# A change to a kernel

A Trainium2 kernel in Tile. Each change is traced through the code before it is run; then its result is given, and at the end why.

## The inputs

From the reference program:

~~~python
kernel_name = 'mk_gnn_resnorm_d2_gnn_r8_989f23'
~~~

The reference program's inputs, by name, type and shape:

~~~text
x: float32 [12500, 64]
src: int32 [400000]
dst: int32 [400000]
edge_attr_64: float32 [400000, 64]
L0_gnn_W1_l: float32 [64, 64]
L0_gnn_b1_l: float32 [64]
L0_gnn_W1_r: float32 [64, 64]
L0_gnn_W2_l: float32 [64, 64]
L0_gnn_b2_l: float32 [64]
L0_gnn_W2_r: float32 [64, 64]
L1_gnn_Wq: float32 [64, 64]
L1_gnn_bq: float32 [64]
L1_gnn_Wk: float32 [64, 64]
L1_gnn_bk: float32 [64]
L1_gnn_We: float32 [64, 64]
L1_gnn_be: float32 [64]
L1_gnn_Wv: float32 [64, 64]
L1_gnn_bv: float32 [64]
~~~

## The kernel

This version passes the check below. Parts that the changes do not touch are left out, as marked.

~~~python
from contextlib import ExitStack
import numpy as np
import concourse.bass as bass
import concourse.tile as tile
from concourse import mybir
from concourse._compat import with_exitstack
from concourse.bass import ds
from concourse.masks import make_identity
F32 = mybir.dt.float32
F16 = mybir.dt.float16
BF16 = mybir.dt.bfloat16
F8 = mybir.dt.float8e4
I32 = mybir.dt.int32
AF = mybir.ActivationFunctionType
ALU = mybir.AluOpType
AX = mybir.AxisListType
ET = mybir.EngineType
PSUM = bass.MemoryType.PSUM
DRAM = bass.MemoryType.DRAM
P = 128
D = 64
H = 4
DH = D // H
TPG = 25
WIN = 256
WIN_LOG2 = 8
NBB = 7
EPS = 1e-5
N_NODES = 12500
N_EDGES = 400000
NB = -(-N_NODES // P)
NT = N_EDGES // P
B1 = 44
B2 = 60
START = 3000
XB = 14
AHEAD = 400
DMAX = 5
LOWS = 8
F1 = D + 1
HEAD = 625
OVER = 375
ROWS = NT + 40
QUARTERS = [(s, min(25, NB - s)) for s in range(0, NB, 25)]
PLAN = 5
SG = 125
CUT = (12, 13)
SPAN = ((0.87, 8.0), (0.94, 8.0))
TT = 5
GW = 52
MARGIN = 1600
BACK = 256
UNIT = 16.0
HOTS = (10, 10)
WINS = (4, 3)
def edges_before(d):
    return N_EDGES * (min(d, N_NODES) / N_NODES) ** 0.5
def windows_of(block):
    best, cut = [0.0] + [1e30] * P, [None] * (P + 1)
    for a in range(P):
        for n in range(1, min(DMAX, P - a) + 1):
            m = edges_before(block * P + a + n) - edges_before(block * P + a)
            t = int(-(-(m + 5 * m ** 0.5 + 2) // P))
            cost = t * (263 + 25.5 * n)
            if best[a] + cost < best[a + n]:
                best[a + n], cut[a + n] = best[a] + cost, (a, n, t)
    found, a = [], P
    while a:
        found.append(cut[a])
        a = cut[a][0]
    return found[::-1]
class Plan:
    def __init__(self, b0, b1):
        self.blocks, pieces = [], []
        for b in range(b0, b1):
            of_block = []
            for a, n, t in windows_of(b):
                of_block.append((a, n, len(pieces), t))
                pieces += [(b * P + a, j) for j in range(t)]
            self.blocks.append(of_block)
        self.batches = []
        for q in range(0, len(pieces), P):
            part = pieces[q:q + P]
            lo = max(0, int(edges_before(part[0][0]) // P) - 16)
            hi = min(NT, int(edges_before(part[-1][0]) // P) + 17)
            head = hi + max(j for _, j in part) < HEAD
            assert head or max(lo - 1, 0) >= OVER
            self.batches.append((lo, hi - lo, any(j for _, j in part), head))
        pieces += [(N_NODES, 0)] * (-len(pieces) % P)
        self.table = np.array([[d, d * NB, 0, j, j + 1] for d, j in pieces], np.float32)
        self.table = self.table.reshape(-1, P, PLAN).transpose(1, 0, 2)
PLANS = Plan(0, B1), Plan(B1, B2)
PLAN_TABLE = np.ascontiguousarray(np.concatenate([p.table for p in PLANS], axis=1))
def first_group(block):
    return int((edges_before(block * P) - MARGIN) // (TT * P))
@with_exitstack
def tile_gnn(ctx: ExitStack, tc, x, src, dst, edge, W1l, b1l, W1r, W2l, b2l, W2r,
             Wq, bq, Wk, bk, We, be, Wv, bv, plan, out):
    nc = tc.nc
    N, E = N_NODES, N_EDGES
    assert x.shape[0] == N and src.shape[0] == E
    TS = sum(CUT)
    ES = TS * P
    assert E == SG * ES
    NP = NB * P
    TMAX = max(CUT)
# ... lines 107 to 112 left out
    G0 = first_group(B1)
    NG = NT // TT - G0
    BASE = B1 * P - BACK
    NACC = NP - BASE + GW
    dram = ctx.enter_context(tc.tile_pool(name="dram", bufs=1, space=DRAM))
    kv_tab = dram.tile([NP, 2 * D], F32, name="kv_tab")
    q_tab = dram.tile([NP + P, 3 * D], BF16, name="q_tab")
    x1_tab = dram.tile([P, NB, D], F32, name="x1_tab")
    h_tab = dram.tile([P, NB, D], F32, name="h_tab")
    t1_tab = dram.tile([NP, 3 * F1], BF16, name="t1_tab")
    t2_tab = dram.tile([NP, 3 * F1], BF16, name="t2_tab")
    head_tab = dram.tile([HEAD, 2, P], F32, name="head_tab")
    tail_tab = dram.tile([ROWS - OVER, 2, P], F32, name="tail_tab")
    f_tab = dram.tile([NT], F32, name="f_tab")
    f2_tab = dram.tile([2 * SG], F32, name="f2_tab")
    f5_tab = dram.tile([NT // TT], F32, name="f5_tab")
    a_tabs = [dram.tile([P, NB * P], F8, name=f"a_tab{b}") for b in range(B1)]
    fast = ctx.enter_context(ExitStack())
    const = fast.enter_context(tc.tile_pool(name="const", bufs=1))
    ends = fast.enter_context(tc.tile_pool(name="ends", bufs=8))
    def rows(table, b, nb):
        return table[b * P:(b + nb) * P, :].rearrange("(b p) d -> p b d", p=P)
    ident = const.tile([P, P], F32, name="ident")
    make_identity(nc, ident)
    iota = const.tile([P, P], F32, name="iota")
    nc.gpsimd.iota(iota, pattern=[[1, P]], base=0, channel_multiplier=0, allow_small_or_imprecise_dtypes=True)
    part = const.tile([P, 1], F32, name="part")
    nc.gpsimd.iota(part, pattern=[[0, 1]], base=0, channel_multiplier=1, allow_small_or_imprecise_dtypes=True)
    ones = const.tile([3, P], BF16, name="ones")
    nc.vector.memset(ones, 1.0)
    ones_col = const.tile([P, 1], F32, name="ones_col")
    nc.vector.memset(ones_col, 1.0)
    eps = const.tile([P, 1], F32, name="eps")
    nc.vector.memset(eps, EPS)
    w1 = const.tile([D + 1, 2, D], F32, name="w1")
    w2 = const.tile([D + 1, 2, D], F32, name="w2")
    wkvq = const.tile([D + 1, 3 * D], F32, name="wkvq")
    we2 = const.tile([P, P], F32, name="we2")
    be8 = const.tile([3, 8, D], BF16, name="be8")
    nc.vector.memset(we2, 0.0)
    startb = const.tile([P, SG, 2], F32, name="startb")
    start_i = const.tile([1, SG, 2], I32, name="start_i")
    rec = const.tile([P, NB], F32, name="rec")
    cnt = const.tile([P, NB], F32, name="cnt")
    raw = const.tile([P, NB], F32, name="raw")
    bad = const.tile([P, 32], F32, name="bad")
    nc.vector.memset(bad, 0.0)
    bad_i = const.tile([1, 1], I32, name="bad_i")
    def gather_rows(to, table, idx):
        nc.gpsimd.indirect_dma_start(out=to, out_offset=None, in_=table,
                                     in_offset=bass.IndirectOffsetOnAxis(ap=idx, axis=0))
    def layer_norm(work, y, nb, to, most):
        def per_row(a):
            return a[:, :nb].rearrange("p (b o) -> p b o", o=1).to_broadcast([P, nb, D])
        m = work.tile([P, most], F32, name="ln_m")
# ... lines 168 to 170 left out
        sq = work.tile([P, most, D], F32, name="ln_sq", bufs=1)
        nc.scalar.activation(sq[:, :nb, :], y, AF.Square)
        v = work.tile([P, most], F32, name="ln_v")
# ... lines 174 to 177 left out
    def per_node(r, b, nb):
        return r[:, b:b + nb].rearrange("p (b o) -> p b o", o=1).to_broadcast([P, nb, D])
    def together(*streams):
        going = [[gen, total, part, 0.0] for gen, total, part in streams]
        while going:
            first = min(going, key=lambda g: g[2][0] + g[3] / g[1] * (g[2][1] - g[2][0]))
            cost = next(first[0], None)
            if cost is None:
                going.remove(first)
            else:
                first[3] += cost
    sage = fast.enter_context(ExitStack())
    big = sage.enter_context(tc.tile_pool(name="big", bufs=1))
    node = sage.enter_context(tc.tile_pool(name="node", bufs=2))
    ps = sage.enter_context(tc.tile_pool(name="ps", bufs=1, space=PSUM))
    def misc():
        return ps.tile([P, 512], F32, name="misc", bufs=2)
    def first_destinations():
        firsts_i = prep.tile([SG, TS], I32, name="firsts_i")
        nc.sync.dma_start(firsts_i, dst.rearrange("(g t e) -> g t e", t=TS, e=P)[:, :, 0])
        firsts = prep.tile([SG, TS], F32, name="firsts")
        nc.vector.tensor_copy(firsts, firsts_i)
        nc.sync.dma_start(f_tab.rearrange("(g t) -> g t", t=TS), firsts)
        f5 = prep.tile([SG, TS // TT], F32, name="f5")
        nc.vector.tensor_copy(f5, firsts.rearrange("g (a t) -> g a t", t=TT)[:, :, 0])
        nc.sync.dma_start(f5_tab.rearrange("(g t) -> g t", t=TS // TT), f5)
        f2 = prep.tile([SG, 2], F32, name="f2")
# ... lines 205 to 207 left out
    def edges_table(k):
        size = 2 * TT * P
        at = k // HEAD % 2 * 4 * size
        by_tile = space[:SG, at:at + 4 * size].bitcast(I32).rearrange("g (i t e) -> g i t e", t=TT, e=P)
        s_k, d_k = by_tile[:, 0, :, :], by_tile[:, 1, :, :]
        for to, ends in ((s_k, src), (d_k, dst)):
            nc.sync.dma_start(to, ends[k * P:(k + HEAD) * P].rearrange("(g t e) -> g t e", t=TT, e=P))
        e_k = space[:SG, at + 2 * size:at + 4 * size].bitcast(F32).rearrange("g (t k e) -> g t k e", k=2, e=P)
        hi = e_k[:, :, 1, :].bitcast(I32)
        nc.vector.tensor_scalar(hi, s_k, 7, None, op0=ALU.arith_shift_right)
        nc.vector.tensor_scalar(s_k, s_k, P - 1, None, op0=ALU.bitwise_and)
        nc.vector.scalar_tensor_tensor(e_k[:, :, 0, :], d_k, float(NB), hi, op0=ALU.mult, op1=ALU.add)
        nc.scalar.copy(e_k[:, :, 1, :], s_k)
        if k == 0:
            nc.sync.dma_start(head_tab.rearrange("(g t) k e -> g t k e", t=TT), e_k)
        a = max(k, OVER)
        nc.sync.dma_start(tail_tab[a - OVER:k + HEAD - OVER].rearrange("(g t) k e -> g t k e", t=TT), e_k[(a - k) // TT:])
    def weights():
        ws = prep.tile([D, 8, D], F32, name="ws")
        for i, w in enumerate((W1l, W1r, W2l, W2r, Wk, Wv, Wq, We)):
            nc.scalar.dma_start(ws[:, i, :], w)
        for row, b in ((w1[D:D + 1, 1, :], b1l), (w2[D:D + 1, 1, :], b2l), (wkvq[D:D + 1, 0:D], bk),
                       (wkvq[D:D + 1, D:2 * D], bv), (wkvq[D:D + 1, 2 * D:], bq)):
            nc.scalar.dma_start(row, b.rearrange("(o d) -> o d", o=1))
        be_f = prep.tile([1, D], F32, name="be_f")
        nc.scalar.dma_start(be_f, be.rearrange("(o d) -> o d", o=1))
        be_b = prep.tile([1, 3, D], BF16, name="be_b")
        nc.vector.tensor_copy(be_b[:, 0, :], be_f)
        nc.vector.tensor_tensor(be_f, be_f, be_b[:, 0, :], ALU.subtract)
        nc.vector.tensor_copy(be_b[:, 1, :], be_f)
        nc.vector.tensor_tensor(be_b[:, 2, :], be_f, be_b[:, 1, :], ALU.subtract)
        be_3 = prep.tile([3, D], BF16, name="be_3")
        for i in range(3):
            nc.scalar.dma_start(be_3[i:i + 1, :], be_b[:, i, :])
        nc.vector.tensor_copy(be8, be_3.rearrange("k (o d) -> k o d", o=1).to_broadcast([3, 8, D]))
        wt = misc().rearrange("p (k d) -> p k d", k=8)[:D]
        for i in range(8):
            nc.tensor.transpose(wt[:, i, :], ws[:, i, :], ident[:D, :D])
        for i, to in enumerate((w1[:D, 0, :], w1[:D, 1, :], w2[:D, 0, :], w2[:D, 1, :], wkvq[:D, 0:D],
                                wkvq[:D, D:2 * D], wkvq[:D, 2 * D:], we2[:D, :D])):
            nc.vector.tensor_copy(to, wt[:, i, :])
        nc.vector.tensor_copy(we2[D:, D:], wt[:, 7, :])
    def with_ones(tile):
        nc.vector.memset(tile[:, :, D:D + 1], 1.0)
        for i in (1, 2):
            nc.vector.memset(tile[:, :, i * F1 + D:i * F1 + F1], 0.0)
        return tile
    space = big.tile([P, NB * 3 * F1], BF16, name="feats2")
    feats2 = space.rearrange("p (b k) -> p b k", b=NB)
    iota16 = big.tile([P, NB * DMAX], F16, name="iota16")
    nc.gpsimd.iota(iota16, pattern=[[1, NB * DMAX]], base=0, channel_multiplier=0,
                   allow_small_or_imprecise_dtypes=True)
    iota_l = big.tile([P, P, LOWS], BF16, name="iota_l")
    nc.vector.tensor_copy(iota_l, iota.rearrange("p (l o) -> p l o", o=1).to_broadcast([P, P, LOWS]))
    iota_w = big.tile([P, GW, TT], BF16, name="iota_w")
    nc.vector.tensor_copy(iota_w, iota[:, :GW].rearrange("p (w o) -> p w o", o=1).to_broadcast([P, GW, TT]))
    plan_sb = big.tile([P, PLAN_TABLE.shape[1], PLAN], F32, name="plan_sb")
    nc.sync.dma_start(plan_sb, plan)
    acc = big.tile([F1, NACC], F32, name="acc")
    start5 = big.tile([P, NG], F32, name="start5")
    at5 = big.tile([1, NG], I32, name="at5")
    def group_starts():
        nc.sync.dma_start(startb, f2_tab.rearrange("(o n) -> o n", o=1).to_broadcast([P, 2 * SG]))
        nc.vector.tensor_copy(start_i, startb[0:1, :, :])
        nc.sync.dma_start(start5, f5_tab[G0:].rearrange("(o n) -> o n", o=1).to_broadcast([P, NG]))
        nc.vector.tensor_scalar(at5, start5[0:1, :], float(BASE), 0.0, op0=ALU.subtract, op1=ALU.max)
        nc.vector.tensor_reduce(bad[0:1, 5:6], start5[0:1, :], AX.X, ALU.min)
        nc.vector.tensor_scalar(bad[0:1, 5:6], bad[0:1, 5:6], float(BASE), None, op0=ALU.is_lt)
    def pieces_of(pl, b, k):
        lo, n, more, head = pl.batches[b]
        table, base = (head_tab, 0) if head else (tail_tab, OVER)
        first = work.tile([P, 160], F32, name="first")
        nc.sync.dma_start(first[:, :n], f_tab[lo:lo + n].rearrange("(o n) -> o n", o=1).to_broadcast([P, n]))
        count = work.tile([P, 1], F32, name="count")
        nc.vector.tensor_scalar(first[:, :n], first[:, :n], plan_sb[:, k, 0:1], None, op0=ALU.is_lt, op1=ALU.add,
                                accum_out=count)
        nc.vector.tensor_scalar(count, count, float(lo - 1 - base), 0.0, op0=ALU.add, op1=ALU.max)
        idx = work.tile([P, 3], I32, name="idx")
        nc.vector.tensor_scalar(idx, plan_sb[:, k, 2:5], count, None, op0=ALU.add)
        tables = [work.tile([P, 2, P], F32, name=f"rows{i}", bufs=1 if i == 0 else 2) for i in range(not more, 3)]
        for i, to in enumerate(tables):
            i += not more
            gather_rows(to.rearrange("p k e -> p (k e)"), table.rearrange("t k e -> t (k e)"), idx[:, i:i + 1])
        at = work.tile([P, 1], F32, name="at")
        nc.vector.tensor_scalar(first[:, :P], tables[0][:, 0, :], plan_sb[:, k, 1:2], None,
                                op0=ALU.is_lt, op1=ALU.add, accum_out=at)
        past = work.tile([P, P], I32, name="past")
        nc.vector.tensor_scalar(past, iota, at, None, op0=ALU.is_lt)
        for i in range(2):
            nc.vector.copy_predicated(tables[-2][:, i, :], past, tables[-1][:, i, :])
        nc.vector.tensor_scalar(tables[-2][:, 0, :], tables[-2][:, 0, :], plan_sb[:, k, 1:2], None, op0=ALU.subtract)
        turned = misc()[:, :2 * P].rearrange("p (k e) -> p k e", k=2)
        for i in range(2):
            nc.tensor.transpose(turned[:, i, :], tables[-2][:, i, :], ident)
        place = work.tile([P, P], F32, name="place", bufs=3)
        nc.scalar.copy(place, turned[:, 0, :])
        low = work.tile([P, P], BF16, name="low_bits", bufs=3)
        nc.scalar.copy(low, turned[:, 1, :])
        return place, low
    def cost_of(window):
        return window[3] * (263 + 25.5 * window[1])
    def build(pl, b0, k0, keep, products):
        columns = [pieces_of(pl, 0, k0), pieces_of(pl, 1, k0 + 1)]
        before = None
        for b, of_block in enumerate(pl.blocks):
            A = work.tile([P, NB, P], F8, name="A", bufs=2)
            whole, done = sum(map(cost_of, of_block)), 0.0
            for window in of_block:
                a, n, q0, t = window
                with tc.high_priority(offset=AHEAD):
                    win = pw.tile([P, 512], F32, name="win", bufs=WINS[not keep])[:, :NB * n]
                    for j in range(t):
                        batch, col = divmod(q0 + j, P)
                        if col == 0 and batch + 2 < len(pl.batches):
                            columns.append(pieces_of(pl, batch + 2, k0 + batch + 2))
                        place, bits = columns[batch]
                        if col % LOWS == 0:
                            low = work.tile([P, P, LOWS], BF16, name="low")
                            nc.vector.tensor_tensor(
                                low, iota_l, bits[:, col:col + LOWS].rearrange("p (o c) -> p o c", o=1)
                                .to_broadcast([P, P, LOWS]), ALU.is_equal)
                        hot = side.tile([P, NB * DMAX], BF16, name="hot", bufs=HOTS[not keep])[:, :NB * n]
                        nc.vector.tensor_scalar(hot, iota16[:, :NB * n], place[:, col:col + 1], None, op0=ALU.is_equal)
                        nc.tensor.matmul(win, low[:, :, col % LOWS], hot, start=(j == 0), stop=(j == t - 1))
                    nc.scalar.mul(A[:, :, a:a + n], win.rearrange("p (d b) -> p b d", b=NB), UNIT, saturate=True)
                done += cost_of(window)
                if before:
                    before(done / whole)
                    while keep and kept and done / whole >= kept[0][0]:
                        keep(b - 1, last, *kept.pop(0)[1])
                yield cost_of(window)
            before = products.begin(b0 + b, A)
            last, kept = A, [(i / 4, q) for i, q in enumerate(QUARTERS)]
        before(1.0)
        while keep and kept:
            keep(b, last, *kept.pop(0)[1])
    def edges_of(g, n):
        s_t = node.tile([P, n, TT], I32, name="s_t")
        d_t = node.tile([P, n, TT], BF16, name="d_t")
        for ends in (src, dst):
            by_tile = node.tile([P, P], I32, name="by_tile", bufs=1)[:n * TT, :]
            a = (G0 + g) * TT
            nc.sync.dma_start(by_tile, ends.rearrange("(t e) -> t e", e=P)[a:a + n * TT, :])
            by_f = node.tile([P, P], F32, name="by_f", bufs=1)[:n * TT, :]
            nc.scalar.copy(by_f, by_tile)
            turned = misc()[:, :n * TT]
            nc.tensor.transpose(turned, by_f, ident[:n * TT, :n * TT])
            turned = turned.rearrange("p (g t) -> p g t", t=TT)
            if ends is src:
                nc.scalar.copy(s_t, turned)
            else:
                nc.vector.tensor_tensor(
                    d_t, turned,
                    start5[:, g:g + n].rearrange("p (g o) -> p g o", o=1).to_broadcast([P, n, TT]), ALU.subtract)
        return g, s_t, d_t
    def sum_up(g, table, ends):
        g0, s_t, d_t = ends
        msg = work.tile([P, TT, 3 * F1], BF16, name="msg", bufs=4)
        for t in range(TT):
            gather_rows(msg[:, t, :], table, s_t[:, g - g0, t:t + 1])
        hot = work.tile([P, GW, TT], BF16, name="t_hot")
        nc.vector.tensor_tensor(hot, iota_w, d_t[:, g - g0:g - g0 + 1, :].to_broadcast([P, GW, TT]), ALU.is_equal)
        sums = ps.tile([P, GW], F32, name="sums")[:F1, :]
        for t in range(TT):
            for i in range(3):
                nc.tensor.matmul(sums, msg[:, t, i * F1:(i + 1) * F1], hot[:, :, t],
                                 start=(t + i == 0), stop=(t == TT - 1 and i == 2))
        at = nc.values_load(at5[0:1, g:g + 1], engines=[ET.DVE], min_val=0, max_val=NP - BASE,
                            skip_runtime_bounds_check_because="a node, from BASE")
        into = acc[:, ds(at, GW)]
        nc.vector.tensor_tensor(into, into, sums, ALU.add)
    def gathered(block, table, then, engine, first_ends=None):
        todo = [(b, min(4, NB - b)) for b in range(block, NB, 4)]
        g0 = first_group(block) - G0
        ends = [first_ends or edges_of(g0, min(25, NG - g0))]
        engine.memset(acc, 0.0)
        for g in range(g0, NG):
            if (g - g0) % 25 == 5 and g + 20 < NG:
                ends.append(edges_of(g + 20, min(25, NG - g - 20)))
            sum_up(g, table, ends[(g - g0) // 25])
            yield 1
            done = (g + 1 + G0) * TT * P - MARGIN
            while todo and (g == NG - 1 or edges_before((todo[0][0] + todo[0][1]) * P) < min(done, N_EDGES - MARGIN)):
                of_gathered(*todo.pop(0), then)
    def parts(y, to, left=None):
        nb = y.shape[1]
        if left is None:
            left = node.tile([P, 4, D], F32, name="left")[:, :nb, :]
        nc.scalar.copy(to[:, :, 0, :], y)
        nc.vector.tensor_tensor(left, y, to[:, :, 0, :], ALU.subtract)
        nc.scalar.copy(to[:, :, 1, :], left)
        nc.vector.tensor_tensor(to[:, :, 2, :], left, to[:, :, 1, :], ALU.subtract)
    turned_rows = [big.tile([D + 1, 4 * P], F32, name=f"turned{i}") for i in range(2)]
# ... lines 401 to 403 left out
    def to_columns(a, nb, to=None):
        turned = misc()[:D, :]
        for i in range(nb):
            nc.tensor.transpose(turned[:, i * P:(i + 1) * P], a[:, i, :], ident)
        if to is None:
            to = turned_rows[turn[0] % 2]
            turn[0] += 1
        nc.scalar.copy(to[:D, :nb * P], turned[:, :nb * P])
        return to
    def by_part(a):
        return a.rearrange("p b (k d) -> p b k d", k=3)[:, :, :, :D]
    def load_x(to, b, nb):
        full = min(nb, N // P - b)
        if full:
            nc.sync.dma_start(to[:, :full, :], rows(x, b, full))
        if full < nb:
            nc.vector.memset(to[:, full, :], 0.0)
            nc.sync.dma_start(to[:N % P, full, :], x[N - N % P:, :])
    def left_right(b, nb, sums, unit, own, w):
        mean = node.tile([P, 4, D], F32, name="mean", bufs=1)[:, :nb, :]
        nc.vector.scalar_tensor_tensor(mean, sums[:, :, :D], 1.0 / unit, per_node(rec, b, nb), op0=ALU.mult, op1=ALU.mult)
        left = to_columns(mean, nb, node.tile([D, 4 * P], F32, name="left_columns", bufs=1))
        right = to_columns(own, nb)
        both = misc().rearrange("p (b d) -> p b d", d=D)[:, :nb, :]
        for i in range(nb):
            nc.tensor.matmul(both[:, i, :], right[:, i * P:(i + 1) * P], w[:, 1, :], start=True, stop=False)
            nc.tensor.matmul(both[:, i, :], left[:, i * P:(i + 1) * P], w[:D, 0, :], start=False, stop=True)
        return both
    def first_features():
        x_all = space[:, :2 * NB * D].bitcast(F32).rearrange("p (b d) -> p b d", d=D)
        left = space[:, 2 * NB * D:2 * (NB + 3 * XB) * D].bitcast(F32).rearrange("p (i b d) -> p i b d", b=XB, d=D)
        for b in range(0, NB, XB):
            load_x(x_all[:, b:b + XB, :], b, XB)
        for i, b in enumerate(range(0, NB, XB)):
            to = feats1[:, b:b + XB, :]
            parts(x_all[:, b:b + XB, :], by_part(to), left[:, i % 3, :, :])
            nc.sync.dma_start(rows(t1_tab, b, XB), to)
    def first_layer(b, nb, sums, unit):
        x_b = node.tile([P, 4, D], F32, name="x_b", bufs=3)[:, :nb, :]
# ... lines 443 to 447 left out
        h = node.tile([P, 4, D], F32, name="h")[:, :nb, :]
# ... lines 449 to 453 left out
    def second_layer(b, nb, sums, unit):
        x_b = node.tile([P, 4, D], F32, name="x_b", bufs=3)[:, :nb, :]
        load_x(x_b, b, nb)
        h = node.tile([P, 4, D], F32, name="h")[:, :nb, :]
# ... lines 458 to 460 left out
        y = node2.tile([P, 4, D], F32, name="y")[:, :nb, :]
        nc.vector.tensor_tensor(y, both, x_b, ALU.add)
        o = node2.tile([P, 4, D], F32, name="o")[:, :nb, :]
# ... lines 464 to 466 left out
        kv = node2.tile([P, 4, 2 * D], F32, name="kv")[:, :nb, :]
        q = node2.tile([P, 4, D], F32, name="q")[:, :nb, :]
        qp = node2.tile([P, 4, 3, D], BF16, name="qp")[:, :nb, :, :]
        for i in range(0, nb, 2):
            n = min(2, nb - i)
            kvq = misc()[:, :6 * D].rearrange("p (b d) -> p b d", d=3 * D)
            for j in range(n):
# ... lines 474 to 478 left out
        nc.sync.dma_start(rows(q_tab, b, nb), qp.rearrange("p b k d -> p b (k d)"))
    def of_gathered(b, nb, then):
        sums = misc()[:, :4 * F1].rearrange("p (b d) -> p b d", d=F1)[:, :nb, :]
        for i in range(nb):
            a = (b + i) * P - BASE
            nc.tensor.transpose(sums[:, i, :], acc[:, a:a + P], ident[:F1, :F1])
        then(b, nb, sums, 1.0)
    class Products:
        def __init__(self, feats, then):
            self.feats, self.then, self.aggs, self.sums = feats, then, {}, {}
        def begin(self, b, A, s0=0):
            if b // 2 not in self.aggs:
                self.aggs[b // 2] = pw.tile([P, 2, 3 * F1], F32, name="agg", bufs=5 - WINS[self.then is second_layer]), []
            agg, there = self.aggs[b // 2]
            done = [0]
            def up_to(part):
                while done[0] < part * A.shape[1]:
                    s = s0 + done[0]
                    nc.tensor.matmul(agg[:, b % 2, :], A[:, done[0], :], self.feats[:, s, :],
                                     start=(s == 0), stop=(s == NB - 1))
                    done[0] += 1
                    if s == NB - 1:
                        there.append(b)
                        if len(there) == 2:
                            self.collect(b - b % 2, agg)
            return up_to
        def collect(self, b, agg):
            if b // 4 not in self.sums:
                self.sums[b // 4] = node.tile([P, 4, F1], F32, name="sums4"), []
            sums, there = self.sums[b // 4]
            nc.vector.tensor_reduce(sums[:, b % 4:b % 4 + 2, :], agg.rearrange("p b (k d) -> p b d k", k=3),
                                    AX.X, ALU.add)
            there.append(b)
            if len(there) == 2:
                self.then(b - b % 4, 4, sums, UNIT)
    def again(products):
        for b in range(B1):
            for s, n in QUARTERS:
                A = side.tile([P, QUARTERS[0][1], P], F8, name="A2", bufs=5)[:, :n, :]
                nc.sync.dma_start(A, a_tabs[b].rearrange("p (s d) -> p s d", d=P)[:, s:s + n, :])
                products.begin(b, A, s)(1.0)
                yield 1
    def keep(b, A, s, n):
        nc.sync.dma_start(a_tabs[b][:, s * P:(s + n) * P], A[:, s:s + n, :].rearrange("p b d -> p (b d)"))
    def whole_cost(pl):
        return sum(cost_of(w) for b in pl.blocks for w in b)
    work = sage.enter_context(tc.tile_pool(name="work", bufs=2))
    with tc.tile_pool(name="side1", bufs=1) as side, tc.tile_pool(name="prep", bufs=1) as prep, \
            tc.tile_pool(name="pw1", bufs=1, space=PSUM) as pw:
        feats1 = with_ones(side.tile([P, NB, 3 * F1], BF16, name="feats1"))
        with tc.high_priority(offset=START):
            first_destinations()
            edges_table(0)
            group_starts()
            ends1 = edges_of(0, 25)
            first_features()
        none = prep.tile([ROWS - NT, 2, P], F32, name="none")
        nc.gpsimd.memset(none, float(NB * NP))
        nc.sync.dma_start(tail_tab[NT - OVER:], none)
        for k in range(HEAD, NT, HEAD):
            edges_table(k)
        with_ones(feats2)
        weights()
        together((build(PLANS[0], 0, 0, keep, Products(feats1, first_layer)), whole_cost(PLANS[0]), (0, 1)),
                 (gathered(B1, t1_tab, first_layer, nc.gpsimd, ends1), NG, (0, 1)))
    total = node.tile([P, 1], F32, name="total")
# ... lines 545 to 548 left out
    for col, block in ((3, B1), (4, B2)):
        e = first_group(block) * TT * P - 1
        last_d = node.tile([1, 1], I32, name="last_d")
        nc.sync.dma_start(last_d, dst[e:e + 1].rearrange("(o e) -> o e", o=1))
        nc.vector.tensor_scalar(bad[0:1, col:col + 1], last_d, float(block * P), None, op0=ALU.is_ge)
    zero = node.tile([P, 3 * D], BF16, name="zero", bufs=1)
    nc.vector.memset(zero, 0.0)
    nc.sync.dma_start(q_tab[NP:, :], zero)
    products = Products(feats2, second_layer)
    side = sage.enter_context(tc.tile_pool(name="side2", bufs=1))
    node2 = sage.enter_context(tc.tile_pool(name="node2", bufs=2))
    pw = sage.enter_context(tc.tile_pool(name="pw2", bufs=1, space=PSUM))
    together((build(PLANS[1], B1, len(PLANS[0].batches), None, products), whole_cost(PLANS[1]), (0, 1)),
             (again(products), B1 * len(QUARTERS), (0, 1)),
             (gathered(B2, t2_tab, second_layer, nc.vector), NT // TT - first_group(B2), (0, 1)))
# ... lines 564 to 566 left out
    big = fast.enter_context(tc.tile_pool(name="attn_big", bufs=1))
    acc = big.tile([D, NP + P], F32, name="acc_a")
    startp = big.tile([P, SG, 2], F32, name="startp")
    nc.vector.tensor_scalar(startp, startb, part, None, op0=ALU.add)
    nc.vector.memset(acc, 0.0)
    def one_hot(pool, group, drel):
        i, e0, c, T, W = group
        hot = pool.tile([P, TMAX * P], F32, name="hot", bufs=2)[:, :T * W].rearrange("p (t w) -> p t w", w=W)
        d = drel.rearrange("p (t o) -> p t o", o=1)
        nc.vector.tensor_tensor(hot, iota[:, :W].rearrange("p (o w) -> p o w", o=1).to_broadcast([P, T, W]),
                                d.to_broadcast([P, T, W]), ALU.is_equal)
        return hot
    def start_of(group, engine):
        i = group[0]
        return nc.values_load(start_i.rearrange("o g j -> o (g j)")[0:1, i:i + 1], engines=[engine],
                              min_val=0, max_val=N - 1,
                              skip_runtime_bounds_check_because="a destination is one of the N nodes")
    def window_sums(ps, group, msg, hot):
        i, e0, c, T, W = group
        sums = ps.tile([D, P], F32, name="sums", bufs=2)[:, :W]
        for t in range(T):
            nc.tensor.matmul(sums, msg[:, t, :], hot[:, t, :], start=(t == 0), stop=(t == T - 1))
        into = acc[:, ds(start_of(group, ET.DVE), W)]
        nc.vector.tensor_tensor(into, into, sums, ALU.add)
    def attend(work, ps, group, got):
        i, e0, c, T, W = group
        kv, ea, hotT, qw = got
        prod = work.tile([P, TMAX, D], F32, name="prod", bufs=2)
        for a in range(0, T, 8):
            n = min(8, T - a)
            turned = ps.tile([P, 512], F32, name="turned", bufs=2).rearrange("p (t e) -> p t e", e=P)
            eaT = work.tile([P, 4, P], F32, name="eaT", bufs=2)
            ee = ps.tile([P, 8, D], F32, name="ee", bufs=2)
            qe = ps.tile([P, 8, D], F32, name="qe", bufs=2)
# ... lines 601 to 619 left out
        score = work.tile([P, TMAX * H], F32, name="score", bufs=2)[:, :T * H]
# ... lines 621 to 623 left out
        msg = work.tile([P, TMAX, D], F32, name="msg", bufs=2)
# ... lines 625 to 629 left out
    def finish(work, ps, b, nb):
        back = ps.tile([P, 512], F32, name="turned", bufs=2).rearrange("p (b d) -> p b d", d=D)
        for i in range(nb):
            nc.tensor.transpose(back[:, i, :], acc[:, (b + i) * P:(b + i + 1) * P], ident[:D, :D])
        y = work.tile([P, 7, D], F32, name="y", bufs=2)[:, :nb, :]
        nc.sync.dma_start(y, x1_tab[:, b:b + nb, :])
        nc.vector.tensor_tensor(y, y, back[:, :nb, :], ALU.add)
        o = work.tile([P, 7, D], F32, name="o", bufs=2)
# ... lines 638 to 643 left out
    with tc.tile_pool(name="attn_work", bufs=3) as work, \
            tc.tile_pool(name="attn_ps", bufs=1, space=PSUM) as ps:
        before, col = None, 9
        final = [(b, min(7, NB - b)) for b in range(0, NB, 7)]
        for group in groups:
            i, e0, c, T, W = group
            s_i = ends.tile([P, TMAX], I32, name="s_i")[:, :T]
            nc.sync.dma_start(s_i, src[e0:e0 + T * P].rearrange("(p t) -> p t", p=P))
            d_i = ends.tile([P, TMAX], I32, name="d_i")[:, :T]
            nc.sync.dma_start(d_i, dst[e0:e0 + T * P].rearrange("(p t) -> p t", p=P))
            drel = work.tile([P, TMAX], F32, name="drel")[:, :T]
            nc.vector.tensor_scalar(drel, d_i, startb.rearrange("p g j -> p (g j)")[:, i:i + 1], None, op0=ALU.subtract)
            kv = work.tile([P, TMAX, 2 * D], F32, name="kv", bufs=4)
            for t in range(T):
                gather_rows(kv[:, t, :], kv_tab, s_i[:, t:t + 1])
            ea = work.tile([P, TMAX, D], F32, name="ea")
            nc.sync.dma_start(ea[:, :T, :], edge[e0:e0 + T * P, :].rearrange("(p t) d -> p t d", p=P))
            d_row = work.tile([P, TMAX * P], I32, name="d_row", bufs=2)[:W, :T * P]
            nc.sync.dma_start(d_row, dst[e0:e0 + T * P].rearrange("(o e) -> o e", o=1).to_broadcast([W, T * P]))
            qw = work.tile([P, 3 * D], BF16, name="qw")[:W, :]
            nc.sync.dma_start(qw, q_tab[ds(start_of(group, ET.SP), W), :])
            hotT = work.tile([P, TMAX * P], BF16, name="hotT", bufs=2)[:W, :T * P]
# ... lines 666 to 679 left out
        for b, nb in final:
            finish(work, ps, b, nb)
        dst_a = dst.rearrange("(g e) -> g e", e=ES)
        for k in range(0, ES, ES // 4):
            d_a = work.tile([SG, ES // 4 + 1], I32, name="d_a")
# ... lines 685 to 690 left out
            wrong = work.tile([SG, ES // 4], F32, name="wrong", bufs=1)
            nc.vector.tensor_tensor(wrong, d_a[:, :ES // 4], d_a[:, 1:], ALU.is_gt)
            nc.vector.tensor_reduce(bad[:SG, 28 + 4 * k // ES:29 + 4 * k // ES], wrong, AX.X, ALU.max)
        span = work.tile([SG, 4], F32, name="span")
        last = work.tile([SG, 4], I32, name="last")
# ... lines 696 to 703 left out
        one = work.tile([P, 1], F32, name="one")
        nc.vector.tensor_reduce(one, bad, AX.X, ALU.max)
        turned = ps.tile([P, 512], F32, name="turned", bufs=2)[0:1, :P]
        nc.tensor.transpose(turned, one, ident)
        bad_f = work.tile([1, 1], F32, name="bad_f")
# ... lines 709 to 716 left out
def general_gnn(ctx: ExitStack, tc, x, src, dst, edge, W1l, b1l, W1r, W2l, b2l, W2r,
             Wq, bq, Wk, bk, We, be, Wv, bv, out):
    nc = tc.nc
    N = x.shape[0]
    E = src.shape[0]
    NG = E // (P * TPG)
    assert E == NG * P * TPG and NG <= P
    NB = -(-N // P)
    NP = NB * P
    NACC = NP + WIN
    batches = [(b, min(NBB, NB - b)) for b in range(0, NB, NBB)]
# ... lines 728 to 730 left out
    const = ctx.enter_context(tc.tile_pool(name="g_const", bufs=1))
    big = ctx.enter_context(tc.tile_pool(name="g_big", bufs=1))
    dram = ctx.enter_context(tc.tile_pool(name="g_dram", bufs=1, space=DRAM))
    h_tab = dram.tile([NP, D], F32, name="g_h_tab")
    kv_tab = dram.tile([NP, 2 * D], F32, name="g_kv_tab")
    q_tab = dram.tile([NP, D], F32, name="g_q_tab")
    def rows(table, b, nb):
        return table[b * P:(b + nb) * P, :].rearrange("(b p) d -> p b d", p=P)
    ident = const.tile([P, P], F32, name="ident")
    make_identity(nc, ident)
    iota_i = const.tile([P, WIN], I32, name="iota_i")
    nc.gpsimd.iota(iota_i, pattern=[[1, WIN]], base=0, channel_multiplier=0)
    iota = const.tile([P, WIN], F32, name="iota")
    nc.vector.tensor_copy(iota, iota_i)
    ones = const.tile([1, P], F32, name="ones")
    nc.vector.memset(ones, 1.0)
    eps = const.tile([P, 1], F32, name="eps")
    nc.vector.memset(eps, EPS)
    w1l = const.tile([D + 1, D + 1], F32, name="w1l")
    w1r = const.tile([D + 1, D], F32, name="w1r")
    w2l = const.tile([D, D], F32, name="w2l")
    w2r = const.tile([D + 1, D], F32, name="w2r")
    wkvq = const.tile([D + 1, 3 * D], F32, name="wkvq")
    we2 = const.tile([P, P], F32, name="we2")
    be8 = const.tile([1, 8, D], F32, name="be8")
# ... lines 756 to 758 left out
    startb = const.tile([P, NG], F32, name="startb")
    start_i = const.tile([1, NG], I32, name="start_i")
    more_i = const.tile([1, NG], I32, name="more_i")
    any_i = const.tile([1, 1], I32, name="any_i")
    rec = const.tile([P, NB], F32, name="rec")
    acc = big.tile([D + 1, NACC], F32, name="acc")
    x_sb = big.tile([P, NB, D], F32, name="x_sb")
    with tc.tile_pool(name="g_prep", bufs=1) as prep, \
            tc.tile_pool(name="g_prep_ps", bufs=1, space=PSUM) as pps:
        d_i = prep.tile([P, NG, TPG], I32, name="d_i")
        nc.sync.dma_start(d_i, dst_g.rearrange("g p t -> p g t"))
        ws = prep.tile([D, 8, D], F32, name="ws")
# ... lines 771 to 777 left out
        wt = pps.tile([D, 8, D], F32, name="wt")
# ... lines 779 to 784 left out
        d_f = prep.tile([P, NG, TPG], F32, name="d_f")
        nc.vector.tensor_copy(d_f, d_i)
        lo = prep.tile([P, NG], F32, name="lo")
        hi = prep.tile([P, NG], F32, name="hi")
        nc.vector.tensor_reduce(lo, d_f, AX.X, ALU.min)
        nc.vector.tensor_reduce(hi, d_f, AX.X, ALU.max)
        ends = []
        for part, op in ((lo, ALU.min), (hi, ALU.max)):
            turned = pps.tile([NG, P], F32, name=f"turned_{op.name}")
            nc.tensor.transpose(turned, part, ident)
            col = prep.tile([NG, 1], F32, name=f"col_{op.name}")
            nc.vector.tensor_reduce(col, turned, AX.X, op)
            spread = prep.tile([NG, P], F32, name=f"spread_{op.name}")
            nc.vector.tensor_copy(spread, col.to_broadcast([NG, P]))
            end = pps.tile([P, NG], F32, name=f"end_{op.name}")
# ... lines 800 to 803 left out
        span = prep.tile([1, NG], I32, name="span")
        nc.vector.tensor_sub(span, ends[1][0:1, :], startb[0:1, :])
        nc.vector.tensor_scalar(more_i, span, WIN_LOG2, None, op0=ALU.arith_shift_right)
        more_f = prep.tile([1, NG], F32, name="more_f")
        nc.vector.tensor_copy(more_f, more_i)
        any_f = prep.tile([1, 1], F32, name="any_f")
        nc.vector.tensor_reduce(any_f, more_f, AX.X, ALU.max)
        nc.vector.tensor_copy(any_i, any_f)
    def window_sums(pools, msg, width, dst_rel, start):
        work, ps = pools
        sums = ps.tile([D + 1, WIN], F32, name="sums", bufs=2)
        for t in range(TPG):
            hot = work.tile([P, WIN], F32, name="hot", bufs=6)
            nc.vector.tensor_scalar(hot, iota, dst_rel[:, t:t + 1], None, op0=ALU.is_equal)
            nc.tensor.matmul(sums[:width, :], msg[:, t, :width], hot, start=(t == 0), stop=(t == TPG - 1))
        into = acc[:width, ds(start, WIN)]
        nc.vector.tensor_tensor(into, into, sums[:width, :], ALU.add)
    def relative(make, dst_i, g):
        dst_rel = make([P, TPG], F32, name="dst_rel")
        nc.vector.tensor_scalar(dst_rel, dst_i, startb[:, ds(g, 1)], None, op0=ALU.subtract)
        return dst_rel
    def start_of(g, engines):
        return nc.values_load(start_i[0:1, ds(g, 1)], engines=engines, min_val=0, max_val=N - 1,
                              skip_runtime_bounds_check_because="a destination is one of the N nodes")
    def edge_sums(name, width, load, gather, messages, work_bufs):
        nc.vector.memset(acc[:, :NACC // 2], 0.0)
        nc.gpsimd.memset(acc[:, NACC // 2:], 0.0)
        with tc.tile_pool(name=f"g_{name}_work", bufs=work_bufs) as work, \
                tc.tile_pool(name=f"g_{name}_ps", bufs=1, space=PSUM) as ps, \
                tc.tile_pool(name=f"g_{name}_pipe", bufs=1) as pipe_pool:
            pools = work, ps
            def compute(pipe, g, got):
                msg, dst_rel = messages(pools, got)
                window_sums(pools, msg, width, dst_rel, start_of(g, [ET.DVE]))
# ... lines 838 to 843 left out
        with tc.If(left > 0):
            with tc.tile_pool(name=f"g_{name}_more", bufs=1) as work, \
                    tc.tile_pool(name=f"g_{name}_more_ps", bufs=1, space=PSUM) as ps:
                pools = work, ps
                with tc.For_i(0, NG, 1) as g:
# ... lines 849 to 853 left out
                    with tc.For_i(0, more, 1) as w:
# ... lines 855 to 857 left out
                        window_sums(pools, msg, width, dst_rel, at)
    def gather_rows(to, table, idx, t):
        nc.gpsimd.indirect_dma_start(
            out=to, out_offset=None, in_=table,
            in_offset=bass.IndirectOffsetOnAxis(ap=idx[:, t:t + 1], axis=0))
    def load_ends(make, g):
        si = make([P, TPG], I32, name="si")
        di = make([P, TPG], I32, name="di")
        nc.sync.dma_start(si, src_g[ds(g, 1)].rearrange("o p t -> (o p) t"))
        nc.sync.dma_start(di, dst_g[ds(g, 1)].rearrange("o p t -> (o p) t"))
        return si, di
    def sage_sums(name, table, counted):
        def gather(make, g, got):
            si, di = got
            msg = make([P, TPG, D + 1], F32, name="msg")
            if counted:
                nc.vector.memset(msg[:, :, D:], 1.0)
            for t in range(TPG):
                gather_rows(msg[:, t, :D], table, si, t)
            return msg, relative(make, di, g)
        edge_sums(name, D + counted, load_ends, gather, lambda pools, got: got, 2)
    def to_rows(tr, fT, b, nb, a):
        turned = tr.tile([D, NBB * P], F32, name="turned")
        for i in range(nb):
            nc.tensor.transpose(turned[:, i * P:(i + 1) * P], a[:, i, :], ident)
        nc.scalar.copy(fT[:D, b * P:(b + nb) * P], turned[:, :nb * P])
    def layer_norm(work, y, nb, to):
        def per_row(a):
            return a[:, :nb].rearrange("p (b o) -> p b o", o=1).to_broadcast([P, nb, D])
        m = work.tile([P, NBB], F32, name="ln_m")
# ... lines 888 to 890 left out
        sq = work.tile([P, NBB, D], F32, name="ln_sq")
        nc.scalar.activation(sq[:, :nb, :], y, AF.Square)
        v = work.tile([P, NBB], F32, name="ln_v")
# ... lines 894 to 897 left out
    with tc.tile_pool(name="g_feat", bufs=1) as feat:
        fT = feat.tile([D + 1, NP], F32, name="fT")
        nc.vector.memset(fT[D:D + 1, :], 1.0)
        with tc.tile_pool(name="g_x_ps", bufs=2, space=PSUM) as tr:
# ... lines 902 to 910 left out
        with tc.tile_pool(name="g_u1", bufs=3) as work, \
                tc.tile_pool(name="g_u1_ps", bufs=2, space=PSUM) as ps:
            for b, nb in batches:
                left = ps.tile([P, NBB, D + 1], F32, name="left")
                right = ps.tile([P, NBB, D], F32, name="right")
# ... lines 916 to 922 left out
                h = work.tile([P, NBB, D], F32, name="h")[:, :nb, :]
# ... lines 924 to 930 left out
        with tc.tile_pool(name="g_u2", bufs=2) as work, \
                tc.tile_pool(name="g_u2_ps", bufs=1, space=PSUM) as ps:
            for b, nb in batches:
                left = ps.tile([P, NBB, D], F32, name="left")
                right = ps.tile([P, NBB, D], F32, name="right")
# ... lines 936 to 940 left out
                y = work.tile([P, NBB, D], F32, name="y")[:, :nb, :]
# ... lines 942 to 948 left out
                kv = work.tile([P, NBB, 2 * D], F32, name="kv")
                q = work.tile([P, NBB, D], F32, name="q")
                for i in range(0, nb, 2):
                    n = min(2, nb - i)
                    kvq = ps.tile([P, 2, 3 * D], F32, name="kvq", bufs=2)
# ... lines 954 to 960 left out
    def gather_kvq(make, g, got):
        si, di = got
        ea = make([P, TPG, D], F32, name="ea")
        nc.sync.dma_start(ea, edge_g[ds(g, 1)].rearrange("o p t d -> (o p) t d"))
        kv = make([P, TPG, 2 * D], F32, name="kv")
        q = make([P, TPG, D], F32, name="q")
        for t in range(TPG):
            gather_rows(kv[:, t, :], kv_tab, si, t)
            gather_rows(q[:, t, :], q_tab, di, t)
        return kv, q, ea, relative(make, di, g)
    def attend(pools, got):
        work, ps = pools
        kv, q, ea, dst_rel = got
        prod = work.tile([P, TPG, D], F32, name="prod", bufs=1)
        nc.vector.tensor_tensor(prod, kv[:, :, :D], q, ALU.mult)
        for c in range(0, TPG, 8):
            n = min(8, TPG - c)
            turned = ps.tile([P, 4, P], F32, name="turned", bufs=2)
            eaT = work.tile([P, 4, P], F32, name="eaT", bufs=2)
            ee = ps.tile([P, 8, D], F32, name="ee", bufs=2)
# ... lines 981 to 990 left out
        score = work.tile([P, TPG * H], F32, name="score")
# ... lines 992 to 994 left out
        msg = work.tile([P, TPG, D], F32, name="msg", bufs=1)
# ... lines 996 to 1001 left out
    with tc.tile_pool(name="g_u3", bufs=3) as work, tc.tile_pool(name="g_u3_ps", bufs=2, space=PSUM) as ps:
        for b, nb in batches:
            back = ps.tile([P, NBB, D], F32, name="back")
            for i in range(nb):
                nc.tensor.transpose(back[:, i, :], acc[:D, (b + i) * P:(b + i + 1) * P], ident[:D, :D])
            y = work.tile([P, NBB, D], F32, name="y")[:, :nb, :]
            nc.vector.tensor_tensor(y, x_sb[:, b:b + nb, :], back[:, :nb, :], ALU.add)
            o = work.tile([P, NBB, D], F32, name="o")
# ... lines 1010 to 1015 left out
_INS = ["x", "src", "dst", "edge_attr_64", "L0_gnn_W1_l", "L0_gnn_b1_l", "L0_gnn_W1_r", "L0_gnn_W2_l",
        "L0_gnn_b2_l", "L0_gnn_W2_r", "L1_gnn_Wq", "L1_gnn_bq", "L1_gnn_Wk", "L1_gnn_bk", "L1_gnn_We",
        "L1_gnn_be", "L1_gnn_Wv", "L1_gnn_bv"]
def kernel(**inputs):
# ... lines 1020 to 1026 left out
    for name in _INS:
        a = _np.ascontiguousarray(inputs[name])
        arrays[f"in_{name}_dram"] = a
        args.append(nc.dram_tensor(f"in_{name}_dram", a.shape, _mybir.dt.from_np(a.dtype), kind="ExternalInput").ap())
    arrays["plan_dram"] = PLAN_TABLE
    args.append(nc.dram_tensor("plan_dram", PLAN_TABLE.shape, _mybir.dt.from_np(PLAN_TABLE.dtype), kind="ExternalInput").ap())
    out = nc.dram_tensor("out_0_dram", inputs["x"].shape, _mybir.dt.float32, kind="ExternalOutput").ap()
# ... lines 1034 to 1038 left out
~~~

## The check

Each version is built for the chip and then run in the instruction-level simulator with its race detector on. The run must end, and the outputs must be finite and agree with the reference within bounds. A version can fail by a data race, a semaphore race, a deadlock, NaN or inf, wrong values, a read of memory that it has not written, or a refusal by the build. The simulator fills memory that was never written with NaN and refuses most reads of bytes that still belong to an earlier tile. Tile gives a tile its slot at its first write; tiles of one tag take their slots in the order in which the code first writes them, while other ready work may be reordered; a deadlock over slots is found when the kernel is built.

## Change 1, to the kernel above

~~~diff
--- before.py
+++ after.py
@@ -30,7 +30,7 @@
 N_EDGES = 400000
 NB = -(-N_NODES // P)
 NT = N_EDGES // P
-B1 = 44
+B1 = 42
 B2 = 60
 START = 3000
 XB = 14
@@ -49,19 +49,24 @@
 TT = 5
 GW = 52
 MARGIN = 1600
+SIGMAS = 4.6
+DENSE = (0, 0.98)
 BACK = 256
 UNIT = 16.0
 HOTS = (10, 10)
 WINS = (4, 3)
 def edges_before(d):
     return N_EDGES * (min(d, N_NODES) / N_NODES) ** 0.5
+def past(block):
+    e = edges_before(block * P)
+    return e + 6 * (e * (1 - e / N_EDGES)) ** 0.5 + P
 def windows_of(block):
     best, cut = [0.0] + [1e30] * P, [None] * (P + 1)
     for a in range(P):
         for n in range(1, min(DMAX, P - a) + 1):
             m = edges_before(block * P + a + n) - edges_before(block * P + a)
-            t = int(-(-(m + 5 * m ** 0.5 + 2) // P))
-            cost = t * (263 + 25.5 * n)
+            t = int(-(-(m + SIGMAS * m ** 0.5 + 2) // P))
+            cost = t * (216 + 46 * n)
             if best[a] + cost < best[a + n]:
                 best[a + n], cut[a + n] = best[a] + cost, (a, n, t)
     found, a = [], P
@@ -305,7 +310,7 @@
         nc.scalar.copy(low, turned[:, 1, :])
         return place, low
     def cost_of(window):
-        return window[3] * (263 + 25.5 * window[1])
+        return window[3] * (216 + 46 * window[1])
     def build(pl, b0, k0, keep, products):
         columns = [pieces_of(pl, 0, k0), pieces_of(pl, 1, k0 + 1)]
         before = None
@@ -376,18 +381,17 @@
                             skip_runtime_bounds_check_because="a node, from BASE")
         into = acc[:, ds(at, GW)]
         nc.vector.tensor_tensor(into, into, sums, ALU.add)
-    def gathered(block, table, then, engine, first_ends=None):
+    def gathered(block, table, then, first_ends=None):
         todo = [(b, min(4, NB - b)) for b in range(block, NB, 4)]
         g0 = first_group(block) - G0
         ends = [first_ends or edges_of(g0, min(25, NG - g0))]
-        engine.memset(acc, 0.0)
+        nc.gpsimd.memset(acc, 0.0)
         for g in range(g0, NG):
             if (g - g0) % 25 == 5 and g + 20 < NG:
                 ends.append(edges_of(g + 20, min(25, NG - g - 20)))
             sum_up(g, table, ends[(g - g0) // 25])
             yield 1
-            done = (g + 1 + G0) * TT * P - MARGIN
-            while todo and (g == NG - 1 or edges_before((todo[0][0] + todo[0][1]) * P) < min(done, N_EDGES - MARGIN)):
+            while todo and (g == NG - 1 or past(todo[0][0] + todo[0][1]) <= (g + 1 + G0) * TT * P):
                 of_gathered(*todo.pop(0), then)
     def parts(y, to, left=None):
         nb = y.shape[1]
@@ -484,8 +488,8 @@
             nc.tensor.transpose(sums[:, i, :], acc[:, a:a + P], ident[:F1, :F1])
         then(b, nb, sums, 1.0)
     class Products:
-        def __init__(self, feats, then):
-            self.feats, self.then, self.aggs, self.sums = feats, then, {}, {}
+        def __init__(self, feats, then, end):
+            self.feats, self.then, self.end, self.aggs, self.sums = feats, then, end, {}, {}
         def begin(self, b, A, s0=0):
             if b // 2 not in self.aggs:
                 self.aggs[b // 2] = pw.tile([P, 2, 3 * F1], F32, name="agg", bufs=5 - WINS[self.then is second_layer]), []
@@ -509,8 +513,9 @@
             nc.vector.tensor_reduce(sums[:, b % 4:b % 4 + 2, :], agg.rearrange("p b (k d) -> p b d k", k=3),
                                     AX.X, ALU.add)
             there.append(b)
-            if len(there) == 2:
-                self.then(b - b % 4, 4, sums, UNIT)
+            b, nb = b - b % 4, min(4, self.end - (b - b % 4))
+            if len(there) == nb // 2:
+                self.then(b, nb, sums[:, :nb, :], UNIT)
     def again(products):
         for b in range(B1):
             for s, n in QUARTERS:
@@ -539,8 +544,8 @@
             edges_table(k)
         with_ones(feats2)
         weights()
-        together((build(PLANS[0], 0, 0, keep, Products(feats1, first_layer)), whole_cost(PLANS[0]), (0, 1)),
-                 (gathered(B1, t1_tab, first_layer, nc.gpsimd, ends1), NG, (0, 1)))
+        together((build(PLANS[0], 0, 0, keep, Products(feats1, first_layer, B1)), whole_cost(PLANS[0]), DENSE),
+                 (gathered(B1, t1_tab, first_layer, ends1), NG, (0, 1)))
     total = node.tile([P, 1], F32, name="total")
     nc.vector.tensor_reduce(total, cnt, AX.X, ALU.add)
     all_ps = misc()[0:1, 0:1]
@@ -554,13 +559,13 @@
     zero = node.tile([P, 3 * D], BF16, name="zero", bufs=1)
     nc.vector.memset(zero, 0.0)
     nc.sync.dma_start(q_tab[NP:, :], zero)
-    products = Products(feats2, second_layer)
+    products = Products(feats2, second_layer, B2)
     side = sage.enter_context(tc.tile_pool(name="side2", bufs=1))
     node2 = sage.enter_context(tc.tile_pool(name="node2", bufs=2))
     pw = sage.enter_context(tc.tile_pool(name="pw2", bufs=1, space=PSUM))
-    together((build(PLANS[1], B1, len(PLANS[0].batches), None, products), whole_cost(PLANS[1]), (0, 1)),
-             (again(products), B1 * len(QUARTERS), (0, 1)),
-             (gathered(B2, t2_tab, second_layer, nc.vector), NT // TT - first_group(B2), (0, 1)))
+    together((build(PLANS[1], B1, len(PLANS[0].batches), None, products), whole_cost(PLANS[1]), DENSE),
+             (again(products), B1 * len(QUARTERS), DENSE),
+             (gathered(B2, t2_tab, second_layer), NT // TT - first_group(B2), (0, 1)))
     nc.vector.tensor_tensor(raw, raw, cnt, ALU.not_equal)
     nc.vector.tensor_reduce(bad[:, 8:9], raw, AX.X, ALU.max)
     sage.close()
~~~

### Trace

1. The hunks, in order.
   - `B1 = 42`: the two plans, `a_tabs`, `G0`, `NG`, `BASE`, `NACC`, the `again` range and the guard on the first gathered block all move.
   - `SIGMAS`, `DENSE`, `past` and the new costs: window cutting, `PLAN_TABLE`, and the pacing in `together`.
   - `cost_of`: pacing only.
   - `gathered`: loses `engine`, always clears `acc` on GpSimd, and uses `past` as its completion test.
   - `Products`: gains `end`; `collect` closes a group of `sums4` at `nb // 2` pairs.
   - The call sites pass `B1`, `B2` and `DENSE`.

2. Does the name `past` clash with the tile in `pieces_of`? `past = work.tile([P, P], I32, name="past")` is local to `pieces_of`. `gathered` finds the module function, since no printed line of `tile_gnn` itself binds that name. The argument is a block number, and for block 98 `edges_before` clamps at 400000, giving variance 0 and 400128. That exceeds every group end, but `g == NG - 1` flushes the tail. It closes.

3. Block ranges. `gathered(42)` steps 42, 46, ..., 94 and (98-42)/4 = 14, so every `nb` is 4. `gathered(60)` ends with 96 and `nb` = 2. `of_gathered` reads `acc` from `b*P - BASE`; with b = 42 this is 256, equal to `BACK`. `acc` has NACC = 12544 - 5120 + 52 = 7476 columns, and block 97 ends at 7424. In bounds. Growth of `acc` is 256 fp32 columns, 1 KiB, and `start5` and `at5` gain about ten entries each; the total cannot be formed because of omitted lines.

4. The memset of `acc` is now on GpSimd for both layers. `acc` is an SBUF tile, which GpSimd may write; Tile orders it after the first layer's transposes of `acc`. Legal.

5. The first layer's `collect`. Blocks 0..41 come from one stream. For pair 40, `b // 4` = 10, `nb = min(4, 42 - 40)` = 2, `nb // 2` = 1, so `then(40, 2, sums[:, :2, :], UNIT)` is called after one pair. Only columns 0 and 1 were written and only they are passed. Groups 0..9 have `nb` = 4 and close at two pairs. Block 42 onward is served by `gathered`, so no block is missing. Closes.

6. The second layer's `collect`. `end` = 60, so each group needs two pairs. Group 10 is blocks 40..43. Blocks 40 and 41 now come from `again`, the last two of its 42 blocks, while 42 and 43 come from `build`, its first two. With B1 = 44, blocks 40..43 were all from `again`. Numerically the sums are right: `sums[:, b % 4:b % 4 + 2, :]` gives disjoint halves. How long does the tile live, though?

7. The slots. `sums4` is from `node`, whose default is `bufs=2`. Group 10's tile is first written at the collect of pair 42, early, and released only after the collect of pair 40, at the very end of `again`. So one of two slots is held nearly the whole phase, leaving one for the groups opened by `build` (11..14) and by `again` (up to 9). Can those overlap?

8. Pacing. `together` takes the stream with least progress; both dense streams span `DENSE`. Cutting: nodes in blocks 42..56 have about 24 down to 21 edges. Three nodes at 24 give 72 + 39 + 2 = 113 <= 128, one tile, cost 354; four only fit below about 20.9 edges per node, near block 57. So a block is about 43 windows with nearly equal cost, the last three slightly cheaper: the whole is about 17.5 early-block units. Per unit `again` makes about 42/17.5 = 2.4 blocks.

9. Positions in units of blocks of `again`. A build block's products are issued while the following block is built, so pair (b, b+1) is collected at build unit b + 3 - 42.
   - Group 10 opens at unit 3, position 7.2. It closes at position 42.
   - Group 11 opens with pair 44 at unit 5, position 12, and closes with pair 46 at unit 7, position 16.8.
   - Group k of `again` opens at 4k+2 and closes at 4k+4. Group 3: opens 14, closes 16.
   So code order is: 11 opens, 3 opens, 3 closes (its `then` is emitted), 11 closes. The margins are 2 and 0.8 blocks, against a pacing grain of a quarter block. Group 12 (21.6 to 26.4) encloses group 5 (22 to 24) in the same way.

10. Can the scheduler get past this by reordering? Group 3's first write, the `tensor_reduce` of pair 12, needs a slot of `sums4`. Group 10 holds one, group 11 the other. Group 11's is released after `then(44, 4, ...)` has read it, in `left_right`: `nc.vector.scalar_tensor_tensor(mean, sums[:, :, :D], ...)`. That `mean` is `node.tile(..., name="mean", bufs=1)`. Tiles of a tag are first written in code order, and group 3's `mean` comes before group 11's. Group 3's `mean` reads group 3's sums, which await the slot. So: reduce of group 3 awaits group 11's release; that awaits `mean` of 11; that awaits `mean` of 3; that awaits the reduce of 3. A cycle.
   Group 10 cannot free its slot either: its second pair, blocks 40 and 41, comes after in `again`, and its own `mean` is later in the tag as well. `second_layer` is partly left out, but its `sums` and `unit` likely reach `left_right`, a consumer of both; even without `mean`, the `agg` tag (`5 - WINS[1]` = 2 buffers) is tight, with pair 12 stuck in one buffer.

11. Was there a cycle before? With B1 = 44 each stream has at most one `sums4` group open, two in all, matching two buffers. The new trouble is entirely the straddling group.

12. The remaining places, briefly. `keep` writes `a_tabs` for 42 blocks and `again` reads 42. `agg` pairs do not straddle, since 42 is even. A window overflow at 4.6 sigma and a group finished before 6 sigma are small risks; some guard lines are left out.

13. Weighing. The slot cycle in the second layer follows from emission order and does not depend on run-time timing, so it is met when the kernel is built. Its weakest part is the pacing estimate, but two enclosures are found independently. Overflowed windows would rank far below. The forecast is a deadlock over `sums4`, found by the build.

Verdict before the run: it deadlocks (chance of passing: 6 in 100).

### Result

The version deadlocked.

~~~text
DeadlockException: Deadlock detected!
Tile s_i_49544 (needed by I-49545, InstDMACopy from kernel.py::656) is waiting for a slot of tag 's_i' (without tag= or offset=, a tile's tag is its name) of pool 'ends' (bufs=8); all of that tag's slots are held by s_i_48370, s_i_48497, s_i_48650, s_i_48795, s_i_48948, s_i_49093, s_i_49246, s_i_49391.
Tile d_i_49546 (needed by I-49547, InstDMACopy from kernel.py::658) is waiting for a slot of tag 'd_i' (without tag= or offset=, a tile's tag is its name) of pool 'ends' (bufs=8); all of that tag's slots are held by d_i_48372, d_i_48499, d_i_48652, d_i_48797, d_i_48950, d_i_49095, d_i_49248, d_i_49393.
Tile by_tile_40889 (needed by I-40890, InstDMACopy from kernel.py::355) is waiting for a slot of tag 'by_tile' (without tag= or offset=, a tile's tag is its name) of pool 'node' (bufs=1); all of that tag's slots are held by by_tile_37803.
Tile by_f_37805 (needed by I-37806, InstTensorCopy from kernel.py::357) is waiting for a slot of tag 'by_f' (without tag= or offset=, a tile's tag is its name) of pool 'node' (bufs=1); all of that tag's slots are held by by_f_37798.
Tile h_37588 (needed by I-37589, InstDMACopy from kernel.py::462) is waiting for a slot of tag 'h' (without tag= or offset=, a tile's tag is its name) of pool 'node' (bufs=2); all of that tag's slots are held by h_37111, h_37305.
Tile x_b_38809 (needed by I-38810, InstDMACopy from kernel.py::422) is waiting for a slot of tag 'x_b' (without tag= or offset=, a tile's tag is its name) of pool 'node' (bufs=3); all of that tag's slots are held by x_b_37109, x_b_37303, x_b_37586.
Tile sums4_36363 (needed by I-36364, InstTensorReduce from kernel.py::513) is waiting for a slot of tag 'sums4' (without tag= or offset=, a tile's tag is its name) of pool 'node' (bufs=2); all of that tag's slots are held by sums4_33678, sums4_35677.
[cut]
~~~

## Trying a fix

Step 10 found it: `sums4_36363`, waiting at kernel.py::513 in `collect`, is likely its group 3; the holders `sums4_33678` and `sums4_35677` are likely groups 10 and 11. The `s_i`, `d_i`, `by_tile`, `by_f`, `h` and `x_b` lines are likely consequences; the message is cut. Groups must stop at `B1`.

~~~diff
--- before.py
+++ after.py
@@ -508,13 +508,16 @@
             return up_to
         def collect(self, b, agg):
-            if b // 4 not in self.sums:
-                self.sums[b // 4] = node.tile([P, 4, F1], F32, name="sums4"), []
-            sums, there = self.sums[b // 4]
-            nc.vector.tensor_reduce(sums[:, b % 4:b % 4 + 2, :], agg.rearrange("p b (k d) -> p b d k", k=3),
+            start, end = (0, B1) if b < B1 else (B1, self.end)
+            i = (b - start) % 4
+            first = b - i
+            if first not in self.sums:
+                self.sums[first] = node.tile([P, 4, F1], F32, name="sums4"), []
+            sums, there = self.sums[first]
+            nc.vector.tensor_reduce(sums[:, i:i + 2, :], agg.rearrange("p b (k d) -> p b d k", k=3),
                                     AX.X, ALU.add)
             there.append(b)
-            b, nb = b - b % 4, min(4, self.end - (b - b % 4))
+            nb = min(4, end - first)
             if len(there) == nb // 2:
-                self.then(b, nb, sums[:, :nb, :], UNIT)
+                self.then(first, nb, sums[:, :nb, :], UNIT)
     def again(products):
         for b in range(B1):
~~~

`again` closes 40..41 alone; `build` runs 42..45 through 54..57, then 58..59. Each stream holds at most one `sums4` tile, so two slots suffice and no space is added. Short groups now reach `second_layer` at 40 and 58; `gathered` already gives it `nb` of 2 at block 96. Remaining risks are a hidden second slot cycle, the 4.6 in `SIGMAS`, and left-out lines. A pass is likely. Chance of passing: 85 in 100.

The patched version passed the check.

The run confirms that cutting the groups of `sums4` at `B1` removes the deadlock, and that the rest of the change passes with it; the patched version was not run on a chip. The patch cures the fault for the check and keeps `B1 = 42`. It gives up one full group: the dense streams call `second_layer` 16 times instead of 15. Another place might be `bufs=3` for `sums4`, at least 1040 bytes more per partition; that was not run.

## Why change 1 failed

The deciding rule is the check's: a tile gets its slot at its first write, and tiles of one tag are first written in code order. So when the groups open at once in code order outnumber the two buffers of `sums4`, the next group waits, and the build deadlocks if no holder can be released without work that comes behind that group; by step 10 the order of `mean` does this to group 11. Before the change `B1 = 44` protected these lines: 44 is a multiple of four, so no group of `b // 4` took blocks from both dense streams.

On a chip. The build stops while the instructions are being ordered, so no program exists and nothing reaches a chip.

The trace in hindsight. The forecast of a deadlock was right. Steps 6 to 10 decided it: the straddling group, the pacing and the order of `mean`.

Recounted, 17.5 units and 2.4 blocks per unit hold. Group 11 spans 12 to 16.8 around group 3's 14 to 16, and group 12 spans 21.6 to 26.4 around group 5's 22 to 24.

Step 10 leans on the partly unseen `second_layer` for how `sums` reaches `left_right`. Its `mean` link is not in the shown part of the message.

Step 12's doubts about windows at 4.6 sigma and the 6 sigma test could not be settled by a build that deadlocked. The patched version keeps `SIGMAS`, `past`, `DENSE` and both block boundaries, and passed on the check's inputs.

To carry over. When a block boundary between two interleaved streams is moved, check it against the grouping used for shared tiles (here `b // 4`). A group fed by both streams can hold its slot for the whole phase, so count the groups open at once against `bufs`, and where they exceed it, ask whether a holder can be released without the waiting group.
